# A change to a kernel

A Trainium2 kernel in raw Bass. Each change is traced through the code before it is run; then its result is given, and at the end why.

## The inputs

The reference program's inputs, by name, type and shape:

~~~text
L0_attn_a_x: float32 [4, 512, 128]
L0_attn_a_W1: float32 [128, 256]
L0_attn_a_b1: float32 [256]
L0_attn_a_W2: float32 [128, 256]
L0_attn_a_b2: float32 [256]
L0_attn_a_conv_w: float32 [256, 4]
L0_attn_a_conv_b: float32 [256]
L0_attn_a_A_log: float32 [256, 16]
L0_attn_a_x_proj_w: float32 [256, 96]
L0_attn_a_dt_proj_w: float32 [64, 256]
L0_attn_a_dt_proj_b: float32 [256]
L0_attn_a_D_skip: float32 [256]
L0_attn_a_Wo: float32 [256, 128]
L0_attn_a_bo: float32 [128]
L0_attn_b_Wqkv: float32 [384, 128]
L0_attn_b_bqkv: float32 [384]
L0_attn_b_Wd: float32 [128, 128]
L0_attn_b_bd: float32 [128]
L0_ffn_ln1_g: float32 [128]
L0_ffn_ln1_b: float32 [128]
L0_ffn_ln2_g: float32 [128]
L0_ffn_ln2_b: float32 [128]
L0_ffn_wq: float32 [128, 128]
L0_ffn_bq: float32 [128]
L0_ffn_wk: float32 [128, 128]
L0_ffn_bk: float32 [128]
L0_ffn_wv: float32 [128, 128]
L0_ffn_bv: float32 [128]
L0_ffn_wo: float32 [128, 128]
L0_ffn_bo: float32 [128]
L0_ffn_gate_w: float32 [128, 8]
L0_ffn_gate_b: float32 [8]
L0_ffn_w1: float32 [8, 128, 512]
L0_ffn_b1: float32 [8, 512]
L0_ffn_w2: float32 [8, 512, 128]
L0_ffn_b2: float32 [8, 128]
~~~

## The kernel

This version passes the check below. Parts that the changes do not touch are left out, as marked.

~~~python
from contextlib import ExitStack, contextmanager
import numpy as np
import concourse.bass as bass
import concourse.mybir as mybir
F32 = mybir.dt.float32
U32 = mybir.dt.uint32
BF16 = mybir.dt.bfloat16
ALU = mybir.AluOpType
ACT = mybir.ActivationFunctionType
AX = mybir.AxisListType
P = 128
B, S, H = 4, 512, 128
# ... lines 13 to 138 left out
def mamba_phase(core, nc):
    sem, x_sb = core.sem, core.x
    core.regions_blank = nc.alloc_semaphore("regions_blank")
    with ExitStack() as ctx:
# ... lines 143 to 222 left out
        with nc.Block() as block:
# ... lines 224 to 582 left out
            def _(pe):
# ... lines 584 to 679 left out
                def project_out(b):
                    pe.wait_ge(s["yg_out"], b + 1)
                    if b == 0:
                        pe.wait_ge(s["rest_in"], 16 * (1 + len(later_loads(core))))
                    for t in range(TPB):
                        for k in range(HALVES):
                            last = nc.tensor.matmul(bank(Y)[:, t * H:(t + 1) * H], yg[:, k, t * P:(t + 1) * P],
                                                    Wo[:, k, :], start=(k == 0), stop=(k == HALVES - 1))
                    last.then_inc(s["o_ps"], 1)
                for b in range(B):
# ... lines 690 to 693 left out
                            accumulate(b * N_STATE + n - 1, False)
                    project_out(b)
                    if b == 1:
                        pe.wait_ge(s["f_hn"], 1)
                        for t in range(TPB):
                            last = nc.tensor.transpose(bank(Y + 1)[:, t * P:(t + 1) * P], f_hn[:, t, :], core.ident[:, :])
                        last.then_inc(s["f_hT_ps"], 1)
                    if b == 2:
                        pe.wait_ge(s["f_hT_sb"], 1)
                        for i in range(2):
                            if i == 1:
                                pe.wait_ge(s["f_qk_sb"], 1)
                            nc.tensor.matmul(bank(Y + 1), core.w[("f_wq", "f_wk")[i]], f_hT,
                                             start=True, stop=True).then_inc(s["f_qk_ps"], 1)
def layer_norm_stats(nc, dve, pool_rstd, src, tiles, buf, s, pre, i):
    for t in range(tiles):
        last = nc.vector.bn_stats(buf["stats"][:, t, :], src(t))
    last.then_inc(s[pre + "_stats"], 1)
    dve.wait_ge(s[pre + "_stats"], i)
    dve.sem_inc(s["passed"], 1)
    for t in range(tiles):
        last = nc.vector.bn_aggr(buf["mv"][:, t, :], buf["stats"][:, t, :])
    last.then_inc(s[pre + "_mv"], 1)
    dve.wait_ge(s[pre + "_mv"], i)
    nc.vector.tensor_scalar(buf["var_eps"][:, :], buf["mv"][:, :, 1], EPS, None, ALU.add).then_inc(s[pre + "_var"], 1)
    dve.wait_ge(s[pre + "_rstd"], i)
    for t in range(tiles):
        last = nc.vector.tensor_scalar(buf["out"][:, t, :], src(t), buf["mv"][:, t, 0:1], buf["rstd"][:, t:t + 1],
                                       ALU.subtract, ALU.mult)
    last.then_inc(s[pre + "_done"], 1)
def layer_norm_rstd(nc, pool, core, buf, s, pre, i):
    pool.wait_ge(s[pre + "_var"], i)
    nc.gpsimd.tensor_tensor(buf["rstd"][:, :], buf["var_eps"][:, :], core.minus_half[:, 0:TPB],
                            ALU.pow).then_inc(s[pre + "_rstd"], 1)
LN_NAMES = ("stats", "mv", "var", "rstd", "done")
PARTS = 3
QK_ROWS = PARTS * PARTS * HD
SHIFT_ROWS = QK_ROWS + PARTS
SHIFT_AT = 96
HEAD_COLS = 32
GROUP = P // HEAD_COLS
GROUPS = NH // GROUP
def split_parts(eng, ops, src, part, rest, s, b):
    done = b * (2 * PARTS - 1)
    for j in range(PARTS):
        eng.sem_inc(s["passed"], 1)
        ops.tensor_copy(part[:, :, j, :], src).then_inc(s["split"], 1)
        eng.wait_ge(s["split"], done + 2 * j + 1)
        if j < PARTS - 1:
            ops.tensor_tensor(rest[j], src, part[:, :, j, :], ALU.subtract).then_inc(s["split"], 1)
            eng.wait_ge(s["split"], done + 2 * j + 2)
            src = rest[j]
def query_rows(scr):
    return scr.rearrange("i d h s -> (i d) h s").unsqueeze(1).to_broadcast([PARTS * HD, PARTS, scr.shape[2], S]).rearrange(
        "r j h s -> r j (h s)")
def query_columns(scr):
    return scr.rearrange("i d h s -> (i d) h s")
def key_rows(scr):
    return scr.rearrange("d j h s -> (d j) h s")
# ... lines 753 to 766 stand in the diff
STAGES = 3
V_COLS = HD + 1
V_ROW = NH * V_COLS + HEAD_COLS - V_COLS + 1
def ffn_phase(core, nc, tag, stores=False):
    x_sb, w = core.x, core.w
    rows_scr, y_scr = core.rows_scr[tag], core.y_scr
    q_scr, k_scr = core.q_scr, core.k_scr
    with ExitStack() as ctx:
        def sb(name, shape, dt=F32):
            return ctx.enter_context(nc.sbuf_tensor(tag + name, shape, dt))
        ps = ctx.enter_context(nc.psum_tensor(tag + "ps", [P, 8, 512], F32))
        MAXQ, SCORE, O_BANK, SIDE = (0, 1, 2), (3, 4, 5), 6, 7
        XT_BANK, UP_BANK, DOWN_BANK = (0, 1), (2, 3), (4, 5)
        stats = sb("stats", [P, TPB, 6])
        mv = sb("mv", [P, TPB, 2])
        var_eps = sb("var", [P, 2 * TPB])
        rstd = sb("rstd", [P, 2 * TPB])
        hn = sb("hn", [P, TPB, H])
        xh = sb("xh", [P, TILES, H])
        hnT = sb("hnT", [P, S])
        qk = sb("qk", [P, 2, S])
        part = sb("part", [P, 2, PARTS, S], BF16)
        rest = sb("rest", [P, 2, S])
        operands = sb("operands", [P, 2 * NH * S])
        ops = operands[:, :].bitcast(BF16).rearrange("p (o i h s) -> p o i h s", o=2, i=2, h=NH)
        v_op = sb("v_op", [P, 3, TPB, V_ROW])
        row_min = sb("row_min", [P, 2, NH, TPB])
        min_part = sb("min_part", [P, PARTS, IN_QUARTER], BF16)
        min_rest = sb("min_rest", [P, IN_QUARTER])
        max_part = sb("max_part", [PARTS * IN_QUARTER, QUARTERS, P], BF16)
        e_sb = sb("e", [P, 3, GROUP, S])
        o_raw = sb("o_raw", [P, S])
        z_inv = sb("z_inv", [P, TPB, GROUP])
        o_nat = sb("o_nat", [P, TPB, NH, HD])
        oT = sb("oT", [P, S])
        stats2 = sb("stats2", [P, TPB, 6])
        mv2 = sb("mv2", [P, TPB, 2])
        var2 = sb("var2", [P, TPB])
        rstd2 = sb("rstd2", [P, TPB])
        h2n = sb("h2n", [P, TILES, ROW_COLS])
        h2T = sb("h2T", [P, S])
        lg = sb("lg", [P, TPB, E])
        top = sb("top", [P, TPB])
        first = sb("first", [P, TPB])
        onehot = sb("onehot", [P, TPB, E])
        onehot_b = sb("onehot_b", [P, TPB, E], BF16)
        base = sb("base", [P, B + 1, E])
        place = sb("place", [P, TPB, E])
        place_f = sb("place_f", [P, TPB])
        place_u = sb("place_u", [P, TILES], U32)
        count = sb("count", [P, E])
        tiles_of = sb("tiles_of", [P, E, TILES])
        tile_count = sb("tile_count", [P, E])
        starts = sb("starts", [P, E, E])
        start = sb("start", [P, E])
        begun = sb("begun", [P, SLOTS, E])
        owner_f = sb("owner_f", [P, SLOTS])
        owner_early = sb("owner_early", [P, EARLY], U32)
        owner = sb("owner", [P, LATE], U32)
# ... lines 826 to 840 left out
        ys_early = reuse(EARLY * H).rearrange("p (j c) -> p j c", j=EARLY)
        assert late[0] <= NH * S
        xs_late = reuse(LATE * ROW_COLS).rearrange("p (j c) -> p j c", j=LATE)
        ys_late = reuse(LATE * H).rearrange("p (j c) -> p j c", j=LATE)
        y_tok = reuse(TILES * H).rearrange("p (t c) -> p t c", t=TILES)
        def xs(j):
            return xs_early[:, j, :] if j < EARLY else xs_late[:, j - EARLY, :]
        def ys(j):
            return ys_early[:, j, :] if j < EARLY else ys_late[:, j - EARLY, :]
        names = ("route_early rows_early_out owner_early_out scattered_first passed wall_in ones_in v_set ids_in n_stats n_mv n_var n_rstd xh_out xb_out hn_out hT_ps hT_sb qk_ps qk_sb "
                 "split v_ps v_sb parts_stored max_ps max_out m_split mT_ps m_out "
                 "s_ps e_out pv_ps o_raw_out oT_ps z_out o_out on_ps on_sb wo_ps x2_out xr_out l_stats l_mv l_var l_rstd "
                 "l_out h2_ps h2_sb lg_ps lg_out top_out tie_out rank_out pick_out hot_out hotb_out count_ps base_set "
                 "base_out sum_out picked_out placed_out place_out scattered route owner_out rows_out "
                 "xsT_ps xsT_sb up_ps midT_out stage_out down_ps y_out y_scattered x_out x_stored")
        s = {n: core.sem(tag + n) for n in names.split()}
        op_in = [[core.sem(f"{tag}op_in_{o}_{g}") for g in range(GROUPS)] for o in range(2)]
        m_in = [core.sem(f"{tag}m_in_{k}") for k in range(QUARTERS)]
        xs_in = [core.sem(f"{tag}xs_in_{j}") for j in range(SLOTS)]
        y_in = [core.sem(f"{tag}y_in_{b}") for b in range(B)]
        def stored(b):
            return b if b else B
        def q_op(b, rows):
            return ops[rows, b % 2, 0]
        def k_op(b, rows):
            return ops[rows, b % 2, 1]
        def v_heads(b):
            return v_op[:, b % 3, :, 0:NH * V_COLS].rearrange("p t (h c) -> p t h c", c=V_COLS)
        def v_of(b, t, hd):
            return v_op[:, b % 3, t, hd * V_COLS:hd * V_COLS + HEAD_COLS]
        def tiles(b):
            return slice(b * TPB, (b + 1) * TPB)
        def by_tile(t):
            return t.rearrange("p (t c) -> p t c", t=TPB)
        def quarter_heads(k):
            return slice(k * GROUP, (k + 1) * GROUP)
        def due(i, places):
            return next(((b, k) for k, place in enumerate(places) for b in range(B) if b * UNITS + place == i), None)
        SPLIT_OPS = 2 * PARTS - 1
        side_uses = []
        def side_use(kind, b, k=0):
            side_uses.append((kind, b, k))
        def side_uses_in(m, mu):
            last, before_last, after, i = m - 1, m - 2, m + 1, m * UNITS + mu
            if due(i, AT_TURN_MAXIMA):
                side_use("maxima", *due(i, AT_TURN_MAXIMA))
            if due(i, AT_TURN_GROUP):
                side_use("group", *due(i, AT_TURN_GROUP))
            if 0 <= before_last < B:
                if mu == 0:
                    side_use("logits", before_last)
                if mu == 13:
                    side_use("ranks", before_last)
            if after < B:
                if mu == 25:
                    side_use("normed", after)
                if mu == 28:
                    side_use("project", after, 0)
                if mu == 31:
                    side_use("project", after, 1)
# ... lines 901 to 911 stand in the diff
        for m in range(B + 2):
            for mu in range(UNITS):
                side_uses_in(m, mu)
        def side_left(kind, b, k):
            return {"normed": (s["hT_sb"], b + 1), "project": (s["qk_sb"], 2 * (b - 1) + k + 1), "values": (s["v_sb"], b + 1),
                    "maxima": (s["m_out"], QUARTERS * b + k + 1), "group": (s["o_out"], b * GROUPS + k + 1),
                    "attended": (s["on_sb"], b + 1), "output": (s["x2_out"], b + 1), "hidden": (s["h2_sb"], b + 1),
                    "logits": (s["lg_out"], b + 1), "ranks": (s["base_out"], b + 1)}[kind]
        def side_free(kind, b, k=0):
            i = side_uses.index((kind, b, k))
            return side_left(*side_uses[i - 1])
        QK = slice(0, QK_ROWS)
        QKS = slice(0, SHIFT_ROWS)
        with nc.Block() as block:
            @block.gpsimd
            def _(pool):
                def first_norms(b):
                    pool.wait_ge(s["n_var"], b + 1)
                    nc.gpsimd.tensor_tensor(rstd[:, :], var_eps[:, :], core.minus_half, ALU.pow).then_inc(s["n_rstd"], 1)
                    pool.wait_ge(s["n_rstd"], b + 1)
                    if b >= 1:
                        pool.wait_ge(s["hT_ps"], b)
                    for t in range(TPB):
                        last = nc.gpsimd.tensor_scalar(hn[:, t, :], x_sb[:, b * TPB + t, :], mv[:, t, 0:1],
                                                       rstd[:, TPB + t:TPB + t + 1], ALU.subtract, ALU.mult)
                    last.then_inc(s["hn_out"], 1)
                    for t in range(TPB):
                        last = nc.gpsimd.tensor_scalar(xh[:, b * TPB + t, :], x_sb[:, b * TPB + t, :], mv[:, t, 0:1],
                                                       rstd[:, t:t + 1], ALU.subtract, ALU.mult)
                    last.then_inc(s["xh_out"], 1)
                def split(b):
                    pool.wait_ge(s["qk_sb"], 2 * b)
                    pool.wait_ge(s["parts_stored"], 16 * 2 * PARTS * (b - 1))
                    split_parts(pool, nc.gpsimd, qk[:, :, :], part, (rest[:, :, :], rest[:, :, :]), s, b - 1)
                def output_bias(b):
                    pool.wait_ge(s["xh_out"], b + 1)
                    nc.gpsimd.tensor_tensor(xh[:, tiles(b), :], xh[:, tiles(b), :],
                                            row(core, "f_bo").unsqueeze(1).to_broadcast([P, TPB, H]),
                                            ALU.add).then_inc(s["xb_out"], 1)
                def second_norm(b):
                    pool.wait_ge(s["l_var"], b + 1)
                    nc.gpsimd.tensor_tensor(rstd2[:, :], var2[:, :], core.minus_half[:, 0:TPB],
                                            ALU.pow).then_inc(s["l_rstd"], 1)
                    if b + 1 < B:
                        pool.wait_ge(s["l_rstd"], b + 1)
                        for t in range(TPB):
                            last = nc.gpsimd.tensor_scalar(h2n[:, b * TPB + t, 0:H], xh[:, b * TPB + t, :], mv2[:, t, 0:1],
                                                           rstd2[:, t:t + 1], ALU.subtract, ALU.mult)
                        last.then_inc(s["l_out"], 1)
                def residual(b):
                    pool.wait_ge(s["x2_out"], b + 1)
                    nc.gpsimd.tensor_tensor(x_sb[:, tiles(b), :], x_sb[:, tiles(b), :], xh[:, tiles(b), :],
                                            ALU.add).then_inc(s["xr_out"], 1)
                def scatter(b):
                    pool.wait_ge(s["place_out"], b + 1)
                    for t in range(b * TPB, (b + 1) * TPB):
                        nc.gpsimd.indirect_dma_start(
                            rows_scr, bass.IndirectOffsetOnAxis(ap=place_u[:, t:t + 1], axis=0),
                            h2n[:, t, :], None).then_inc(s["scattered" if b == B - 1 else "scattered_first"], 16)
                nc.gpsimd.memset(v_op[:, :, :, :], 1.0).then_inc(s["v_set"], 1)
# ... lines 972 to 1068 left out
            def _(act):
# ... lines 1070 to 1088 left out
                    if hh == 0 and n >= 3:
                        act.wait_ge(s["pv_ps"], n - 2)
                    act.wait_ge(s["s_ps"], b * UNITS + u + 1)
                    nc.scalar.activation(e_sb[:, n % 3, hh, :], ps[:, SCORE[(b * UNITS + u) % SCORE_BANKS], :], ACT.Exp,
                                         scale=SCALE).then_inc(s["e_out"], 1)
                def shifts_leave(b, k):
                    act.wait_ge(s["mT_ps"], QUARTERS * b + k + 1)
                    if b >= 1:
                        act.wait_ge(m_in[k], 16 * b)
                    nc.scalar.copy(max_part[:, k, :], ps[0:PARTS * IN_QUARTER, SIDE, 0:P]).then_inc(s["m_out"], 1)
                def leave(b, g):
                    act.wait_ge(s["pv_ps"], b * STEPS + (g + 1) * TPB)
                    if b * GROUPS + g >= 1:
                        act.wait_ge(s["oT_ps"], b * GROUPS + g)
                    nc.scalar.copy(o_raw[:, :], ps[:, O_BANK, :]).then_inc(s["o_raw_out"], 1)
                def attended(b):
                    act.wait_ge(s["on_ps"], b + 1)
                    nc.scalar.activation(oT[:, :], ps[:, SIDE, :], ACT.Identity, bias=vec(core, "bv")).then_inc(s["on_sb"], 1)
                def turned_again(b):
                    act.wait_ge(s["h2_ps"], b + 1)
                    nc.scalar.activation(h2T[:, :], ps[:, SIDE, :], ACT.Identity, bias=vec(core, "ln2_b"),
                                         scale=vec(core, "ln2_g")).then_inc(s["h2_sb"], 1)
                def rows_turned(j):
                    act.wait_ge(s["xsT_ps"], j + 1)
                    if j >= 2:
                        act.wait_ge(s["up_ps"], j - 1)
                    nc.scalar.activation(xsT[:, j % 2, :], ps[:, XT_BANK[j % 2], 0:P], ACT.Identity, bias=vec(core, "ln2_b"),
                                         scale=vec(core, "ln2_g")).then_inc(s["xsT_sb"], 1)
                def raised(j):
                    act.wait_ge(s["up_ps"], j + 1)
                    act.wait_ge(s["stage_out"], j + 1)
                    if j >= 2:
                        act.wait_ge(s["down_ps"], j - 1)
                    for f in range(FT):
                        c = F + FT * H + f
                        last = nc.scalar.activation(midT[:, j % 2, f, :], ps[:, UP_BANK[j % 2], f * P:(f + 1) * P], ACT.Relu,
                                                    bias=staged[:, j % STAGES, c:c + 1])
                    last.then_inc(s["midT_out"], 1)
                turned(0)
                values(0)
                for i in range((B + 2) * UNITS):
                    m, mu = divmod(i, UNITS)
                    b, u = divmod(i - LAG, UNITS)
                    last, before_last, after = m - 1, m - 2, m + 1
                    if 0 <= b < B:
                        exponential(b, u)
                        if u in (19, 35, 51):
                            leave(b, u // 16 - 1)
                    if due(i - 1, AT_TURN_MAXIMA):
                        shifts_leave(*due(i - 1, AT_TURN_MAXIMA))
                    if 1 <= b <= B and u == 3:
                        leave(b - 1, GROUPS - 1)
                    if after < B:
                        if mu == 26:
                            turned(after)
                        if mu == 29:
                            biased(after, 0)
                        if mu == 32:
                            biased(after, 1)
# ... lines 1148 to 1167 stand in the diff
                            raised(3)
                        if mu == 15:
                            rows_turned(4)
                            raised(4)
                rows_turned(EARLY)
                rows_turned(EARLY + 1)
                for j in range(EARLY, SLOTS):
                    raised(j)
                    if j + 2 < SLOTS:
                        rows_turned(j + 2)
            @block.vector
            def _(dve):
                def first_stats(b):
                    for t in range(TPB):
                        last = nc.vector.bn_stats(stats[:, t, :], x_sb[:, b * TPB + t, :])
                    last.then_inc(s["n_stats"], 1)
                def first_moments(b):
                    dve.wait_ge(s["n_stats"], b + 1)
                    if b >= 1:
                        dve.wait_ge(s["xh_out"], b)
                    for t in range(TPB):
                        last = nc.vector.bn_aggr(mv[:, t, :], stats[:, t, :])
                    last.then_inc(s["n_mv"], 1)
                def first_variances(b):
                    dve.wait_ge(s["n_mv"], b + 1)
                    nc.vector.tensor_scalar(var_eps[:, 0:TPB], mv[:, :, 1], EPS, None, ALU.add)
                    nc.vector.tensor_scalar(var_eps[:, TPB:], mv[:, :, 1], 1.0 + EPS, EPS * EPS, ALU.mult,
                                            ALU.add).then_inc(s["n_var"], 1)
                def maximum(b, u):
                    dve.wait_ge(s["max_ps"], b * UNITS + u + 1)
                    nc.vector.tensor_reduce(row_min[:, b % 2, u // TPB, u % TPB:u % TPB + 1], ps[:, MAXQ[(b * UNITS + u) % MAX_BANKS], :],
                                            AX.X, ALU.max, negate=True).then_inc(s["max_out"], 1)
                def shift_split(b, k):
                    done = SPLIT_OPS * (QUARTERS * b + k)
                    minus = row_min[:, b % 2, quarter_heads(k), :].rearrange("p h t -> p (h t)")
                    dve.wait_ge(s["max_out"], b * UNITS + (k + 1) * IN_QUARTER)
                    if done:
                        dve.wait_ge(s["mT_ps"], QUARTERS * b + k)
                    nc.vector.tensor_copy(min_part[:, 0, :], minus).then_inc(s["m_split"], 1)
                    dve.wait_ge(s["m_split"], done + 1)
                    nc.vector.tensor_tensor(min_rest[:, :], minus, min_part[:, 0, :], ALU.subtract).then_inc(s["m_split"], 1)
                    dve.wait_ge(s["m_split"], done + 2)
                    nc.vector.tensor_copy(min_part[:, 1, :], min_rest[:, :]).then_inc(s["m_split"], 1)
                    dve.wait_ge(s["m_split"], done + 3)
                    nc.vector.tensor_tensor(min_rest[:, :], min_rest[:, :], min_part[:, 1, :], ALU.subtract).then_inc(s["m_split"], 1)
                    dve.wait_ge(s["m_split"], done + 4)
                    nc.vector.tensor_copy(min_part[:, 2, :], min_rest[:, :]).then_inc(s["m_split"], 1)
                def o_of():
                    return ps[:, SIDE, :].rearrange("p (t h c) -> p t h c", t=TPB, c=HEAD_COLS)
                def divisors(b, g):
                    dve.wait_ge(s["oT_ps"], b * GROUPS + g + 1)
                    nc.vector.reciprocal(z_inv[:, :, :], o_of()[:, :, :, HD]).then_inc(s["z_out"], 1)
                def divided(b, g):
                    dve.wait_ge(s["z_out"], b * GROUPS + g + 1)
                    if g == 0 and b >= 1:
                        dve.wait_ge(s["on_ps"], b)
                    nc.vector.tensor_tensor(o_nat[:, :, g * GROUP:(g + 1) * GROUP, :], o_of()[:, :, :, 0:HD],
                                            z_inv[:, :, :].unsqueeze(3).to_broadcast([P, TPB, GROUP, HD]),
                                            ALU.mult).then_inc(s["o_out"], 1)
                def attended(b):
                    dve.wait_ge(s["wo_ps"], b + 1)
                    dve.wait_ge(s["xb_out"], b + 1)
                    nc.vector.tensor_tensor(xh[:, tiles(b), :], by_tile(ps[:, SIDE, :]), xh[:, tiles(b), :],
                                            ALU.add).then_inc(s["x2_out"], 1)
                def second_stats(b):
                    dve.wait_ge(s["x2_out"], b + 1)
                    for t in range(TPB):
                        last = nc.vector.bn_stats(stats2[:, t, :], xh[:, b * TPB + t, :])
                    last.then_inc(s["l_stats"], 1)
# ... lines 1237 to 1337 left out
                    nc.vector.tensor_scalar(taken[:, 2, 1:E], taken[:, 0, 1:E], float(P), float(CAP), ALU.mult,
                                            ALU.add).then_inc(s["route_early"], 1)
                def route():
                    dve.wait_ge(s["base_out"], B)
                    dve.wait_ge(s["route_early"], 17)
                    nc.vector.tensor_tensor(count[:, :], base[:, B, :], w["regions"], ALU.subtract).then_inc(s["route"], 1)
                    dve.wait_ge(s["route"], 1)
                    nc.vector.tensor_tensor(tiles_of[:, :, :], count[:, :].unsqueeze(2).to_broadcast([P, E, TILES]),
                                            w["tile_edges"].unsqueeze(1).to_broadcast([P, E, TILES]),
                                            ALU.is_gt).then_inc(s["route"], 1)
                    dve.wait_ge(s["route"], 2)
                    nc.vector.tensor_reduce(tile_count[:, :], tiles_of[:, :, :], AX.X, ALU.add).then_inc(s["route"], 1)
                    dve.wait_ge(s["route"], 3)
                    nc.vector.tensor_tensor(taken[:, 1, :], tile_count[:, :], taken[:, 0, :], ALU.subtract).then_inc(s["route"], 1)
                    nc.vector.tensor_scalar(jump[:, 1:E], tile_count[:, 0:E - 1], float(-P), None, ALU.mult).then_inc(s["route"], 1)
                    dve.wait_ge(s["route"], 5)
                    nc.vector.tensor_tensor(starts[:, :, :], before_of, taken[:, 1, :].unsqueeze(1).to_broadcast([P, E, E]),
                                            ALU.mult).then_inc(s["route"], 1)
                    nc.vector.tensor_tensor(jump[:, 1:E], jump[:, 1:E], taken[:, 2, 1:E], ALU.add).then_inc(s["route"], 1)
                    dve.wait_ge(s["route"], 7)
                    nc.vector.tensor_reduce(start[:, :], starts[:, :, :], AX.X, ALU.add).then_inc(s["route"], 1)
                    dve.wait_ge(s["route"], 8)
                    nc.vector.tensor_tensor(begun[:, 0:LATE, :], start[:, :].unsqueeze(1).to_broadcast([P, LATE, E]),
                                            w["slot_ids"][:, 0:LATE].unsqueeze(2).to_broadcast([P, LATE, E]),
                                            ALU.is_le).then_inc(s["route"], 1)
                    dve.wait_ge(s["route"], 9)
                    nc.vector.tensor_tensor(jumps[:, 0:LATE, :], begun[:, 0:LATE, :],
                                            jump[:, :].unsqueeze(1).to_broadcast([P, LATE, E]), ALU.mult).then_inc(s["route"], 1)
                    dve.wait_ge(s["route"], 10)
                    nc.vector.tensor_reduce(row_f[:, 0:LATE], jumps[:, 0:LATE, :], AX.X, ALU.add).then_inc(s["route"], 1)
                    dve.wait_ge(s["route"], 11)
                    nc.vector.tensor_tensor(row_u[:, :], row_f[:, 0:LATE], w["slot_rows"][:, 0:LATE], ALU.add).then_inc(s["rows_out"], 1)
                    nc.vector.tensor_reduce(owner_f[:, 0:LATE], begun[:, 0:LATE, :], AX.X, ALU.add).then_inc(s["route"], 1)
                    dve.wait_ge(s["route"], 12)
                    nc.vector.tensor_scalar(owner[:, :], owner_f[:, 0:LATE], -1.0, None, ALU.add).then_inc(s["owner_out"], 1)
                def stage(j):
                    own = dve.value_load(owner_early[0:1, j:j + 1] if j < EARLY else owner[0:1, j - EARLY:j - EARLY + 1],
                                         min_val=0, max_val=E - 1)
                    if j >= STAGES:
                        dve.wait_ge(s["down_ps"], j - STAGES + 1)
                        dve.wait_ge(s["y_out"], j - STAGES + 1)
                    dve.sem_inc(s["passed"], 1)
                    nc.vector.tensor_copy(staged[:, j % STAGES, :].unsqueeze(1), wall[:, bass.ds(own, 1), :]).then_inc(s["stage_out"], 1)
                def lowered(j):
                    dve.wait_ge(s["down_ps"], j + 1)
                    nc.vector.tensor_tensor(ys(j), ps[:, DOWN_BANK[j % 2], 0:H], staged[:, j % STAGES, WALL - H:],
                                            ALU.add).then_inc(s["y_out"], 1)
                nc.vector.tensor_copy(base[:, 0, :], w["regions"]).then_inc(s["base_set"], 1)
                first_stats(0)
                first_moments(0)
                first_variances(0)
                for i in range((B + 2) * UNITS):
                    m, mu = divmod(i, UNITS)
                    last, before_last, after = m - 1, m - 2, m + 1
                    if m < B:
                        maximum(m, mu)
                    if due(i, AT_SPLIT_MAXIMA):
                        shift_split(*due(i, AT_SPLIT_MAXIMA))
                    if due(i - 1, AT_TURN_GROUP):
                        divisors(*due(i - 1, AT_TURN_GROUP))
# ... lines 1398 to 1408 stand in the diff
                            route_early()
                        if mu == 26 and last == B - 1:
                            dve.wait_ge(s["owner_early_out"], 1)
# ... lines 1412 to 1421 stand in the diff
                    if after < B:
                        if mu == 8:
                            first_stats(after)
                        if mu == 10:
                            first_moments(after)
                            first_variances(after)
                    if 0 <= before_last < B:
                        if mu == 1:
                            logits(before_last)
                        if mu == 2:
                            highest(before_last)
                        if mu == 3:
                            ties(before_last)
                        if mu == 4:
                            ranks(before_last)
                        if mu == 5:
                            picked(before_last)
                        if mu == 6:
                            hot(before_last)
                        if mu == 14:
                            ranked(before_last)
                        if mu == 15:
                            own_rank(before_last)
                            placed(before_last)
                            indexed(before_last)
                route()
                dve.wait_ge(s["owner_out"], 1)
                for j in range(2, SLOTS):
                    lowered(j)
                    if j + STAGES < SLOTS:
                        stage(j + STAGES)
                dve.wait_ge(s["xr_out"], B)
                for b in range(B):
                    dve.wait_ge(y_in[b], 16)
                    nc.vector.tensor_tensor(x_sb[:, tiles(b), :], x_sb[:, tiles(b), :], y_tok[:, tiles(b), :],
                                            ALU.add).then_inc(s["x_out"], 1)
            @block.tensor
            def _(pe):
                def turn(bank, src, done):
                    for t in range(TPB):
                        last = nc.tensor.transpose(ps[:, bank, t * P:(t + 1) * P], src(t), core.ident[:, :])
                    last.then_inc(done, 1)
                def turn_normed(b):
                    pe.wait_ge(s["hn_out"], b + 1)
                    if b >= 1:
                        pe.wait_ge(*side_free("normed", b))
                    turn(SIDE, lambda t: hn[:, t, :], s["hT_ps"])
                def project(b, i):
                    pe.wait_ge(s["hT_sb"], b + 1)
                    if i == 1:
                        pe.wait_ge(*side_free("project", b, 1))
                    nc.tensor.matmul(ps[:, SIDE, :], w[("f_wq", "f_wk")[i]], hnT[:, :],
                                     start=True, stop=True).then_inc(s["qk_ps"], 1)
                def project_values(b):
                    pe.wait_ge(*side_free("values", b))
                    for t in range(TPB):
                        last = nc.tensor.matmul(ps[:, SIDE, t * H:(t + 1) * H], hnT[:, t * P:(t + 1) * P], w["f_wv"],
                                                start=True, stop=True)
                    last.then_inc(s["v_ps"], 1)
# ... lines 1481 to 1524 left out
                def project_out(b):
                    pe.wait_ge(s["on_sb"], b + 1)
                    for t in range(TPB):
                        last = nc.tensor.matmul(ps[:, SIDE, t * H:(t + 1) * H], oT[:, t * P:(t + 1) * P], w["f_wo"],
                                                start=True, stop=True)
                    last.then_inc(s["wo_ps"], 1)
# ... lines 1531 to 1545 left out
                        for r in range(counted):
                            last = nc.tensor.matmul(ps[:, SIDE, t * E:(t + 1) * E],
                                                    w["before"] if r == t else w["all_before"], onehot_b[:, r, :],
                                                    start=(r == 0), stop=(r == counted - 1))
                    last.then_inc(s["count_ps"], 1)
                def turn_rows(j):
                    pe.wait_ge(xs_in[j], 16)
                    if j >= 2:
                        pe.wait_ge(s["xsT_sb"], j - 1)
                    nc.tensor.transpose(ps[:, XT_BANK[j % 2], 0:P], xs(j)[:, 0:H], core.ident[:, :]).then_inc(s["xsT_ps"], 1)
                def up(j):
                    pe.wait_ge(s["xsT_sb"], j + 1)
                    pe.wait_ge(s["stage_out"], j + 1)
                    if j >= 2:
                        pe.wait_ge(s["midT_out"], j - 1)
                    for f in range(FT):
                        last = nc.tensor.matmul(ps[:, UP_BANK[j % 2], f * P:(f + 1) * P],
                                                staged[:, j % STAGES, f * P:(f + 1) * P], xsT[:, j % 2, :], start=True, stop=True)
                    last.then_inc(s["up_ps"], 1)
                def down(j):
                    pe.wait_ge(s["midT_out"], j + 1)
                    if j >= 2:
                        pe.wait_ge(s["y_out"], j - 1)
                    for f in range(FT):
                        c = F + f * H
                        last = nc.tensor.matmul(ps[:, DOWN_BANK[j % 2], 0:H], midT[:, j % 2, f, :],
                                                staged[:, j % STAGES, c:c + H], start=(f == 0), stop=(f == FT - 1))
                    last.then_inc(s["down_ps"], 1)
                for i in range((B + 2) * UNITS):
                    m, mu = divmod(i, UNITS)
                    b, u = divmod(i - LAG, UNITS)
                    last, before_last, after = m - 1, m - 2, m + 1
                    if m < B:
                        for_maximum(m, mu)
                    if 0 <= b < B:
                        score(b, u)
                        if u % GROUP == 2 and u > GROUP:
                            weighted(b, u // GROUP - 1)
                    if 1 <= b <= B and u == 2:
                        weighted(b - 1, STEPS - 1)
                    if i == 6:
                        turn_normed(0)
                    if i == 12:
                        project_values(0)
                    if due(i, AT_TURN_MAXIMA):
                        turn_maxima(*due(i, AT_TURN_MAXIMA))
                    if due(i, AT_TURN_GROUP):
                        turn_group(*due(i, AT_TURN_GROUP))
                    if 0 <= before_last < B:
                        if mu == 0:
                            choose(before_last)
                        if mu == 13:
                            rank(before_last)
                    if after < B:
                        if mu == 25:
                            turn_normed(after)
                        if mu == 28:
                            project(after, 0)
                        if mu == 31:
                            project(after, 1)
# ... lines 1606 to 1631 stand in the diff
                            up(3)
                        if mu == 14:
                            down(2)
                            turn_rows(4)
                            down(3)
                            up(4)
                            down(4)
                turn_rows(EARLY)
                turn_rows(EARLY + 1)
                up(EARLY)
                for j in range(EARLY, SLOTS):
                    if j + 2 < SLOTS:
                        turn_rows(j + 2)
                    if j + 1 < SLOTS:
                        up(j + 1)
                    down(j)
BLK = 16
BLKS = P // BLK
TURNS = BLKS - 1
PADDED = GROUPS * (GROUP * HEAD_COLS + HD)
TURNED = GROUPS * (HEAD_COLS + HD)
SPAN = 2 * BLK
SPANS = P // SPAN
SPAN_AT = [sum(P - SPAN * i for i in range(r)) for r in range(SPANS)]
MT_COLS = sum(P - SPAN * r for r in range(SPANS))
HOPS = 2 * SPANS - 1
HOP_AFTER = {3: 1, 5: 2, 7: 3, 9: 4, 10: 5, 11: 6, 12: 7}
HOOKS = 2 * TURNS
LEAD = 6
MT_HOOKS = (9, 10, 11, 12)
CASTS_AT = {3: ((0, 0),), 4: ((0, 1),), 5: ((1, 0),), 6: ((1, 1),), 7: ((2, 0),), 8: ((2, 1),)}
RESTS_AT = {4: ((0, 0),), 5: ((0, 1),), 6: ((1, 0),), 7: ((1, 1),)}
FIRST_COLS = (slice(0, P), slice(P, 2 * P), slice(2 * P, S))
def delta_phase(core, nc):
    x_sb, w = core.x, core.w
    q_scr, k_scr = core.q_scr, core.k_scr
    e_scr, x_scr = core.e_scr, core.x_scr
    with ExitStack() as ctx:
        def sb(name, shape, dt=F32):
            return ctx.enter_context(nc.sbuf_tensor("d_" + name, shape, dt))
        ps = ctx.enter_context(nc.psum_tensor("d_ps", [P, 8, 512], F32))
        STEP, TURN, TO_ACT, TO_DVE = (0, 1), 2, (3, 4), (5, 6, 7)
        stats = sb("stats", [P, TPB, 6])
        mv = sb("mv", [P, TPB, 2])
        var_eps = sb("var", [P, TPB])
        rstd = sb("rstd", [P, TPB])
        qk = sb("qk", [P, 2, S])
        swap = sb("swap", [P, 2, S])
        rest = sb("rest", [P, 2, S])
        xh = swap[:, 0, :].rearrange("p (t h) -> p t h", t=TPB)
        hT = rest[:, 0, :]
        part = sb("part", [P, 2, PARTS, S], BF16)
        q_op = sb("q_op", [P, NH, S], BF16)
        k_op = sb("k_op", [P, NH, S], BF16)
        shift_rows = slice(SHIFT_AT, SHIFT_AT + PARTS)
        v_raw = sb("v_raw", [P, 2, TPB, NH, HD])
        vn = sb("vn", [P, 4, NH, HD])
        row_min = sb("row_min", [P, 2, NH])
        min_part = sb("min_part", [P, PARTS, NH], BF16)
        min_rest = sb("min_rest", [P, NH])
# ... lines 1692 to 2627 left out
~~~

## The check

Each version is built for the chip and then run in the instruction-level simulator with its race detector on. The run must end, and the outputs must be finite and agree with the reference within bounds. A version can fail by a data race, a semaphore race, a deadlock, NaN or inf, wrong values, a read of memory that it has not written, or a refusal by the build. The simulator fills memory that was never written with NaN and refuses most reads of bytes that still belong to an earlier tile. The race detector takes semaphore waits and drains, with what follows from them, as order. Queue order serves between TensorE's matmuls and transposes, except in the row-tile case below; on another engine it does not order a compute instruction's write after an earlier compute instruction's read, whatever the distance. It also counts as data races, when nothing orders them, two engines on one PSUM bank and 32-partition quadrant, reads included; two matmuls from different row tiles of one tiling mode into one bank and quadrant; and two Pool instructions in which different Q7 cores both read or both write the same 16 partitions, the cores being counted from each operand's start partition. A wait on an engine's compute instruction covers its earlier compute instructions. Most reads of SBUF or PSUM bytes last written under another tensor's name are refused, padding included.

## Change 1, to the kernel above

~~~diff
--- before.py
+++ after.py
@@ -753,14 +753,14 @@
 def rows_of_part(i):
     return slice(i * PARTS * HD, (i + 1) * PARTS * HD)
 UNITS = NH * TPB
-LAG = 32
+LAG = 24
 QUARTERS = 4
 EARLY = ((B - 1) * S - (E - 1) * P) // P
 LATE = SLOTS - EARLY
 IN_QUARTER = UNITS // QUARTERS
 AT_TURN_MAXIMA = (18, 34, 51, 66)
 AT_SPLIT_MAXIMA = (16, 32, 48, 64)
-AT_TURN_GROUP = (55, 71, 86, 102)
+AT_TURN_GROUP = (52, 68, 86, 100)
 STEPS = GROUPS * TPB
 SCORE_BANKS = 3
 MAX_BANKS = 3
@@ -901,11 +901,11 @@
                 if mu == 48:
                     side_use("values", after)
             if 0 <= last < B:
-                if mu == 42:
+                if mu == 40:
                     side_use("attended", last)
-                if mu == 45:
+                if mu == 43:
                     side_use("output", last)
-                if mu == 60:
+                if mu == 58:
                     side_use("hidden", last)
         side_use("normed", 0)
         side_use("values", 0)
@@ -1148,20 +1148,20 @@
                         if mu == 49:
                             values(after)
                     if 0 <= last < B:
-                        if mu == 41 and last == B - 1:
+                        if mu == 39 and last == B - 1:
                             rows_turned(0)
                             rows_turned(1)
-                        if mu == 43:
+                        if mu == 41:
                             attended(last)
-                        if mu == 44 and last == B - 1:
+                        if mu == 42 and last == B - 1:
                             raised(0)
-                        if mu == 50 and last == B - 1:
+                        if mu == 48 and last == B - 1:
                             rows_turned(2)
                             raised(1)
                             raised(2)
-                        if mu == 61:
+                        if mu == 59:
                             turned_again(last)
-                        if mu == 62 and last == B - 1:
+                        if mu == 60 and last == B - 1:
                             rows_turned(3)
                     if before_last == B - 1:
                         if mu == 2:
@@ -1398,11 +1398,11 @@
                     if due(i - 2, AT_TURN_GROUP):
                         divided(*due(i - 2, AT_TURN_GROUP))
                     if 0 <= last < B:
+                        if mu == 44:
+                            attended(last)
+                        if mu == 45:
+                            second_stats(last)
                         if mu == 46:
-                            attended(last)
-                        if mu == 47:
-                            second_stats(last)
-                        if mu == 48:
                             second_moments(last)
                             second_variances(last)
                         if mu == 16 and last == B - 1:
@@ -1412,10 +1412,10 @@
                             dve.wait_ge(s["wall_in"], 16 * E)
                             for j in range(STAGES):
                                 stage(j)
-                        if mu == 49 and last == B - 1:
+                        if mu == 47 and last == B - 1:
                             lowered(0)
                             normed_again(last)
-                        if mu == 51 and last == B - 1:
+                        if mu == 49 and last == B - 1:
                             stage(3)
                             lowered(1)
                             stage(4)
@@ -1606,26 +1606,26 @@
                         if mu == 48:
                             project_values(after)
                     if 0 <= last < B:
-                        if mu == 40 and last == B - 1:
+                        if mu == 38 and last == B - 1:
                             pe.wait_ge(s["e_out"], B * UNITS)
                             pe.wait_ge(s["max_out"], B * UNITS)
                             turn_rows(0)
                             turn_rows(1)
-                        if mu == 42:
+                        if mu == 40:
                             turn_out(last)
-                        if mu == 43 and last == B - 1:
+                        if mu == 41 and last == B - 1:
                             up(0)
-                        if mu == 45:
+                        if mu == 43:
                             project_out(last)
-                        if mu == 47 and last == B - 1:
+                        if mu == 45 and last == B - 1:
                             turn_rows(2)
                             up(1)
                             down(0)
                             up(2)
                             down(1)
-                        if mu == 60:
+                        if mu == 58:
                             turn_again(last)
-                        if mu == 61 and last == B - 1:
+                        if mu == 59 and last == B - 1:
                             turn_rows(3)
                     if before_last == B - 1:
                         if mu == 1:
~~~

### Trace

1. Hunks in order.
- `LAG` goes 32 to 24. This moves every score, exponential, `weighted` and `leave`, touching the SCORE banks 3-5, O_BANK 6, `e_sb`, `o_raw`, `s_ps`, `e_out`, `pv_ps`, `o_raw_out`.
- `AT_TURN_GROUP` goes (55, 71, 86, 102) to (52, 68, 86, 100), touching SIDE bank 7, `oT_ps`, `z_inv`, `o_nat`, `o_out`.
- The bookkeeping list `side_uses` moves attended/output/hidden from 42/45/60 to 40/43/58.
- ACT moves 41, 43, 44, 50, 61, 62 to 39, 41, 42, 48, 59, 60.
- DVE moves 46, 47, 48 to 44, 45, 46, then 49, 51 to 47, 49.
- PE moves 40, 42, 43, 45, 47, 60, 61 to 38, 40, 41, 43, 45, 58, 59.

No shape, buffer or semaphore is new. The trips use `UNITS` = 64, `STEPS` = 16 and `IN_QUARTER` = 16, which follow from four groups of four heads and four tiles.

2. Does the SIDE order still agree with the list? In a middle batch m, PE meets: 0 logits, 2 maxima(m-1,3), 4 group(m-1,1), 13 ranks, 18 maxima(m,0), 22 group(m-1,2), 25 normed, 28 and 31 project, 34 maxima(m,1), 36 group(m-1,3), 40 attended, 43 output, 48 values, 51 maxima(m,2), 52 group(m,0), 58 hidden. The old sequence with 7, 38, 42, 45, 55, 60 gives the same order of kinds. So `side_uses.index` returns the same predecessor for each use. `project_out(b)` has only `pe.wait_ge(s["on_sb"], b + 1)`, which needs attended directly in front: 40 then 43 with nothing between. `project(b, 0)` waits only for `hT_sb`; 25 then 28 has nothing between either.

3. Is a score asked for before its shift rows can be made? Scores of quarters 0-3 start at i = 24, 40, 56, 72 within a batch. The turns stand at 18, 34, 51, 66, the splits at 16, 32, 48, 64, and `shifts_leave` runs one trip after each turn. Each chain begins earlier in PE order than the score it feeds, with 5 or 6 trips left. The load that signals `m_in` and the wait in `score` are left out. A shorter lag can cost a stall; on the printed lines it makes no cycle.

4. Output accumulation, batch 0. `weighted` runs at u = 6, 10, 14, 18, that is i = 30, 34, 38, 42. `leave(0, 0)` is at u = 19, i = 43, and waits `pv_ps` >= 4. Group 0 turns at 52. `weighted(0, 4)` is at i = 46. Then `leave(0, 1)` at 59 waits `oT_ps` >= 1 from the turn at 52. `leave(0, 2)` at 75 waits 2 from 68, `leave(0, 3)` at u = 3 of the next b, i = 91, waits 3 from 86, and `leave(1, 0)` at 107 waits 4 from 100. Can PE stall in `weighted` on a `leave` that needs a later PE turn? The first steps of groups 1, 2, 3 and the next batch stand at 46, 62, 78, 94. The turns their predecessors need lie at -, 52, 68, 86. All are earlier.

5. Same-trip coupling at i = 52. PE's `turn_group` follows maxima(m,2) at 51, whose release is `m_out` from `shifts_leave`, on ACT at i = 52. ACT first does `exponential(b, 28)`, needing `s_ps` for u = 28. PE issues `score(b, 28)` in trip 52 before `turn_group`. With u = 28, hh = 0 and n = 7 for batch 0, the ACT wait is `pv_ps` >= 5, which step 4 of the sequence supplies at i = 46. The gap of one trip closes. At i = 68 the turn needs `shifts_leave` from ACT trip 67, behind u = 43; that score is issued in PE trip 67. At 36 the preceding maxima leave on ACT at 35.

6. DVE releases. Divisors and division come at 53/54, 69/70, 87/88, 101/102. `divided(b, 0)` for b >= 1 waits `on_ps` >= b, which `turn_out(b - 1)` raises at m = b, mu 40, ahead of 54. PE's attended at 40 needs the division at mu 38. ACT's `attended` at 41 feeds PE 43, and DVE's `attended` at 44 waits `wo_ps`. PE cannot run far past DVE because of the three MAXQ banks, yet no DVE trip here waits on a PE trip ahead of it. `xb_out` comes from Pool, where `output_bias` needs only `xh_out`; Pool's loop order is left out.

7. Last batch, m = 4. Scores end at i = 279, mu 23; the last `weighted` is at i = 282, mu 26, inside `1 <= b <= B`; `leave(3, 3)` is at mu 27; the turn is at i = 292, mu 36. PE at 38 still waits `e_out` and `max_out` to `B * UNITS`, so banks 0-5 are drained before `turn_rows`, `up` and `down` take them. This closes the bank conflict question: the counts reach 256 at ACT mu 23 and in the previous batch on DVE.

8. Tail handshakes. ACT 39 drains two `turn_rows` from PE 38. PE 40, ACT 41, PE `up(0)` 41, ACT `raised(0)` 42, PE output 43, DVE 44. PE 45: `down(0)` needs `midT_out` >= 1, from 42. `up(2)` needs `xsT_sb` >= 3, from ACT 48, whose `rows_turned(2)` needs `xsT_ps` >= 3 and `up_ps` >= 1, already issued. `down(1)` needs `raised(1)`, just after. DVE 47 `lowered(0)` needs `down_ps` >= 1; `stage(3)` at 49 needs `y_out` >= 1 from 47. `stage(0..2)` stays at 26. `turn_again` at 58 needs the rows normalised at 47, and ACT drains it at 59. Nothing crosses.

9. Buffers reused earlier: `e_sb` slots still wait `pv_ps` >= n - 2; the SCORE ring's drain is `e_out`; `max_part` waits `m_in[k]` >= 16*b; `o_raw` waits `oT_ps`. Operand reads end 8 trips earlier than before, which only loosens reloads. The `v_op` ring of three is written at mu 49 for batch m + 1, whose slot was last read by batch m - 2; that batch's final step is at mu 26 of m - 1.

10. Forecast: the shift is applied consistently on every engine and preserves the SIDE order. The riskiest new access is group 0's turn into SIDE at 52, one trip after maxima; it rests on `m_out` from `shifts_leave`, reachable as in step 5. The remaining doubt is in left-out queue orders of Pool and the loads. A pass is expected.

Verdict before the run: it passes the check (chance of passing: 88 in 100).

### Result

The version passed the check. It also gave the right result on a Trainium2 chip.

## Why change 1 passed

A near version deadlocked:

~~~text
DeadlockException: Deadlock detected!
simulate(): machine quiescent with 57 timeline(s) still parked — deadlock:
  core 0 I-1798: parked on SemWait { wait: SyncWait { sync_type: semaphore, id: 144, ant_name: Some("f1_l_var"), wait_mode: sem_ge_imm, wait_value: Some(1), wait_reg: None }, receive_overhead_ns: 35 }
  core 0 I-2058: parked on SemWait { wait: SyncWait { sync_type: semaphore, id: 129, ant_name: Some("f1_m_out"), wait_mode: sem_ge_imm, wait_value: Some(6), wait_reg: None }, receive_overhead_ns: 0 }
[cut]
~~~

From that version to this one (the hunks that bear on the fault; 6 others are left out):

~~~diff
--- before.py
+++ after.py
@@ -761,5 +761,5 @@
 AT_TURN_MAXIMA = (18, 34, 51, 66)
 AT_SPLIT_MAXIMA = (16, 32, 48, 64)
-AT_TURN_GROUP = (52, 68, 86, 98)
+AT_TURN_GROUP = (52, 68, 86, 100)
 STEPS = GROUPS * TPB
 SCORE_BANKS = 3
~~~

The easiest break is PE's `turn_group` taking SIDE right behind `turn_maxima`. `side_free` makes it wait for the previous user's release, here `m_out`, which ACT's `shifts_leave` raises one trip after the turn (`due(i - 1, AT_TURN_MAXIMA)`) and behind `exponential(b, u)` of that trip.

In the near version, `98` put group 3 of batch 0 in the same trip as maxima (1, 1), since 64 + 34 = 98. That group's predecessor release is `m_out` at 4·1 + 1 + 1 = 6, the value in the message for I-2058. ACT's release stands in trip 99 behind `exponential(1, 11)`, which waits `s_ps` >= 76. `score(1, 11)` stands in PE's trip 99, behind the parked turn. So each waits for the other. I-1798, parked on `f1_l_var` >= 1, is likely Pool's `second_norm(0)`, starved downstream.

With `AT_TURN_GROUP = (52, 68, 86, 100)`, PE issues `score(1, 11)` of trip 99 first and ACT releases in 99. Group 0 at 52 is tighter: its release is in ACT's trip 52, saved because `score(b, u)` precedes `turn_group` within the trip. The rule comes from the code; the message's wait for `m_out` at 6 fits it, though the lines shown name no engine and do not include ACT's wait.

The trace in hindsight. The forecast was right. Step 5 decided it: it tests the maxima releases that the turns at 52 and 68 need against the score that ACT must pass first, and its "At 36 the preceding maxima leave on ACT at 35" is the exact margin the near version lost. It did not say that a group turn in the same trip as a maxima turn closes a cycle, but its method shows it. 

Steps 3, 6, 9 and 10 lean partly on left-out lines: the waits in `score`, Pool's loop order and the operand loads. The pass settles those doubts for the simulator, and the right result on the chip shows one good run there.

To carry over. When a software-pipelined schedule is shifted, check for each use of a shared PSUM bank that the previous user's release, with everything queued before it on the releasing engine, needs only instructions that the waiting engine issues earlier; two uses in one trip break this if the release comes a trip later behind work the waiter must feed.
